# A change to a kernel

A Trainium2 kernel in raw Bass. Each change is traced through the code before it is run; then its result is given, and at the end why.

## The kernel

This version passes the check below. Parts that the changes do not touch are left out, as marked.

~~~python
from contextlib import ExitStack
import numpy as np
import concourse.bass as bass
from concourse import mybir
F32 = mybir.dt.float32
F16 = mybir.dt.float16
ACT = mybir.ActivationFunctionType
ALU = mybir.AluOpType
AX = mybir.AxisListType
P = 128
C = 64
S = 64
PX = S * S
# ... lines 14 to 19 left out
Q = 4
GI = 2 * Q
BK = 512
# ... lines 23 to 48 left out
def tower_layout(x, fc0_w, fc0_b, w1r, w1i, w2r, w2i, pw_w):
    x, fc0_w, fc0_b, pw_w, w1r, w1i, w2r, w2i = (
        np.asarray(t) for t in (x, fc0_w, fc0_b, pw_w, w1r, w1i, w2r, w2i))
    B = x.shape[0]
# ... lines 53 to 70 left out
def build(nc, d, B, out):
    NP, NG = B // 2, B // GI
    MB = 16
    NB = B // MB
    with ExitStack() as ctx:
        def sem(name):
            return ctx.enter_context(nc.semaphore(name))
        def sb(name, shape):
            return ctx.enter_context(nc.sbuf_tensor(name, shape, F32))
        spec_in = nc.dram_tensor("spec_in", [2, C, NCH, B, MC], F32, kind="Internal").ap()
        spec_out = nc.dram_tensor("spec_out", [NG, 2, K1, C, GI * M2], F32, kind="Internal").ap()
        y_dram = nc.dram_tensor("y_dram", [NP, P, PX], F32, kind="Internal").ap()
        ident = sb("ident", [P, P])
        fw2 = sb("fw2", [P, 4 * M2])
        fw_halves = sb("fw_halves", [P, 4 * M2])
        fw_half = [fw_halves[:].bitcast(F16)[:, j * 4 * M2:(j + 1) * 4 * M2] for j in range(2)]
# ... lines 87 to 93 left out
        gamma = sb("gamma", [P, 1])
        beta = sb("beta", [P, 1])
        fc0t = sb("fc0t", [P, P])
        fc0b = sb("fc0b", [P, 1])
        scale = sb("scale", [P, 1])
        shift = sb("shift", [P, 1])
        bn = sb("bn", [P, 12])
        stats = sb("stats", [P, NP * 48])
        fc1 = sb("fc1", [P, P])
        fc1b = sb("fc1b", [P, 1])
        fc2 = sb("fc2", [P, 1])
        fc2b = sb("fc2b", [P, 1])
        ARENA = 45800
        arena = sb("arena", [P, ARENA])
        def at(off, *shape, parts=P):
            n = int(np.prod(shape))
            assert off + n <= ARENA, (off, shape)
            v = arena[0:parts, off:off + n]
            if len(shape) == 2:
                v = v.rearrange("p (a b) -> p a b", a=shape[0])
            if len(shape) == 3:
                v = v.rearrange("p (a b c) -> p a b c", a=shape[0], b=shape[1])
# ... lines 116 to 122 stand in the diff
            ("sync", nc.sync), ("tensor", nc.tensor), ("scalar", nc.scalar), ("vector", nc.vector), ("gpsimd", nc.gpsimd))}
        def phase_end(eng, n):
            eng.sem_inc(waited[eng.engine], 1)
            eng.drain().then_inc(phase_done, 1)
            eng.wait_ge(phase_done, ENGINES * n)
            eng.sem_inc(waited[eng.engine], 1)
        const_loaded = sem("const_loaded")
        x0_loaded = [sem("x0_loaded_even"), sem("x0_loaded_odd")]
        rows0_done, rows0_copied, cols0_done, cols0_copied = (
            sem("rows0_done"), sem("rows0_copied"), sem("cols0_done"), sem("cols0_copied"))
        fc0_done, fc0_copied, fw_split = sem("fc0_done"), sem("fc0_copied"), sem("fw_split")
        spec0_stored, pw0_done, pw0_copied = sem("spec0_stored"), sem("pw0_done"), sem("pw0_copied")
        x0 = [at(192 * u, 192) for u in range(2)]
        z0 = [at(384 + 256 * u, 256, parts=96) for u in range(2)]
        v0 = at(1024, B, K1, parts=6 * M2 + 1)
        f0m = at(1024 + B * K1, M2, P, parts=6 * M2 + 1)
        f0c = at(1024 + B * K1 + M2 * P, 4, 96, parts=96)
        g0 = at(1024 + B * K1 + M2 * P + 384, P)
        spec0 = [at(8192 + u * NCH * MB * MC, NCH, MB, CH, M2) for u in range(2)]
        assert 1024 + B * K1 + M2 * P + 512 <= 8192
        def sync_spectrum0(sp):
            loads = [(ident[:], "c_ident"), (fw2[:], "c_fw2"), (gh[:], "c_gh"), (ga[:], "c_ga"),
# ... lines 145 to 152 left out
            for u in range(2):
                half_p = slice(u * C, (u + 1) * C)
                sp.dma_start(fc0b[half_p, :], d["fc0_b"].rearrange("(c a) -> c a", a=1)).then_inc(const_loaded, 16)
                sp.dma_start(fc0t[half_p, C * u:C * u + 3], d["fc0_t"]).then_inc(const_loaded, 16)
                sp.dma_start(pw[half_p, u * C:(u + 1) * C], d["pw_t"][0]).then_inc(const_loaded, 16)
                sp.dma_start(pwb[half_p, :], d["pw_b"][0].rearrange("(c a) -> c a", a=1)).then_inc(const_loaded, 16)
                sp.dma_start(fc1[half_p, :], d["fc1_w"]).then_inc(const_loaded, 16)
            sp.dma_start(fc1b[:], d["fc1_b"].rearrange("(c a) -> c a", a=1)).then_inc(const_loaded, 16)
            sp.dma_start(fc2[:], d["fc2_w"]).then_inc(const_loaded, 16)
            sp.dma_start(fc2b[:], d["fc2_b"].rearrange("(c a) -> c a", a=1).to_broadcast([P, 1])).then_inc(const_loaded, 16)
            with sp.Fori(0, NP // 2) as i:
# ... lines 164 to 167 left out
        def tensor_spectrum0(pe):
# ... lines 169 to 173 left out
            with pe.Fori(0, NP // 2) as i:
# ... lines 175 to 189 left out
            pe.wait_ge(cols0_copied, NP + 2)
            with pe.Fori(0, NB) as t:
                for k in range(M2):
                    pe.wait_ge(fc0_copied, t * M2 + (k + 1))
                    pe.matmul(bank[4 + k % 4][:], f0m[:, k, :],
                              v0[:, bass.ds(t * MB, MB), :].rearrange("p b k -> p (b k)"),
                              start=True, stop=True).then_inc(fc0_done, 1)
        def vector_spectrum0(dve):
# ... lines 198 to 202 left out
            for u in range(2):
                half_p = slice(u * C, (u + 1) * C)
                dve.tensor_copy(wst[half_p, :], bank[0][half_p, u * C:(u + 1) * C]).then_inc(pw0_copied, 1)
            dve.tensor_tensor(pwb[:], bank[1][:, 0:1], pwb[:], ALU.add).then_inc(pw0_copied, 1)
            dve.tensor_copy(fw_half[0], fw2[:]).then_inc(fw_split, 1)
            dve.wait_ge(fw_split, 1)
            dve.tensor_tensor(fw_half[1], fw2[:], fw_half[0], ALU.subtract).then_inc(fw_split, 1)
            with dve.Fori(0, NP // 2) as i:
                for u in range(2):
# ... lines 212 to 214 left out
                    dve.tensor_scalar(v0[0:96, bass.ds(i * 4 + 2 * u, 2), :].rearrange("p b k -> p (b k)"),
                                      bank[2 + u][0:96, 0:2 * K1], 1.0, None, ALU.mult).then_inc(cols0_copied, 1)
            with dve.Fori(0, NB // 2 if NB > 1 else 1) as t:
# ... lines 218 to 249 left out
        def sync_mix(sp, l, first):
# ... lines 251 to 267 left out
            with sp.Fori(0, IT - 1) as i:
# ... lines 269 to 273 left out
            for u in range(2):
                half_p = slice(u * C, (u + 1) * C)
                for dst, name in ((gamma, "gamma"), (beta, "beta")):
                    sp.dma_start(dst[half_p, :], d[name][l].rearrange("(c a) -> c a", a=1)).then_inc(layer_loaded, 16)
                if not first:
                    sp.dma_start(wst[half_p, :], d["pw_t"][l]).then_inc(layer_loaded, 16)
                    sp.dma_start(pwb[half_p, :], d["pw_b"][l].rearrange("(c a) -> c a", a=1)).then_inc(layer_loaded, 16)
# ... lines 281 to 283 left out
            sp.sem_inc(waited[sp.engine], 1)
        def tensor_mix(pe, l, first):
            if first:
                pe.sem_inc(mix_free, 2)
            with pe.Fori(0, IT) as i:
                for u in range(2):
# ... lines 290 to 294 left out
                    for j in range(8):
                        by = mixed_by_act if j % 2 == 0 else mixed_by_dve
                        pe.wait_ge(by, n * 4 + (4 * u + j // 2 + 1))
                        pe.sem_inc(waited[pe.engine], 1)
# ... lines 299 to 310 left out
        def scalar_mix(act, l, first):
            if first:
# ... lines 313 to 315 left out
            with act.Fori(0, IT) as i:
# ... lines 317 to 326 left out
        def vector_mix(dve, l, first):
            if first:
                dve.sem_inc(mixed_by_dve, 4)
            with dve.Fori(0, IT) as i:
                for u in range(2):
                    n = l * NCH + i * 2
                    dve.wait_ge(s_loaded[u], (l * IT + i) * 32 + 32)
                    dve.sem_inc(waited[dve.engine], 1)
# ... lines 335 to 352 left out
        hin = [[at((2 * u + par) * PX, PX) for par in range(2)] for u in range(2)]
        yout = [at((4 + u) * PX, PX) for u in range(2)]
        O1 = 6 * PX
        grp = at(O1, C, GI, M2, parts=2 * K1)
        O1 += C * GI * M2
        prs = [at(O1 + u * M2 * P, M2, P, parts=2 * K1) for u in range(2)]
# ... lines 359 to 362 left out
        a2 = [at(O1 + par * RP * C, RP, C) for par in range(2)]
        O1 += 2 * RP * C
        st = [at(O1 + u * 48, 48) for u in range(2)]
        CHAN = (slice(0, C), slice(C, P))
        FREQ = (slice(C, P), slice(0, C))
        h_zeroed, filled = sem("h_zeroed"), sem("filled")
        def sync_inverse(sp, l, first):
            if first:
# ... lines 371 to 377 left out
            def load_pair(g, q):
                u = q % 2
                for v in range(2):
                    px = slice(v * 2048, (v + 1) * 2048)
                    sp.wait_ge(y_done, ((l * NG + g) * Q + q) * 8 + (4 * v + 4))
                    for par in range(2):
                        if first:
                            sp.dma_start(hin[u][par][C * par:C * par + 3, px],
                                         d["x_pair"][g * Q + q, 3 * par:3 * par + 3, px]).then_inc(in_loaded[u][v], 16)
                        else:
                            sp.dma_start(hin[u][par][CHAN[par], px],
                                         y_dram[g * Q + q, CHAN[par], px]).then_inc(in_loaded[u][v], 16)
            load_group(0)
            if first:
                sp.wait_ge(h_zeroed, 4)
            with sp.Fori(0, NG - 1) as g:
# ... lines 394 to 399 left out
        def gpsimd_inverse(pool, l, first):
            with pool.Fori(0, NG) as g:
                G = l * NG + g
                for q in range(Q):
                    pool.wait_ge(rows_done, (G * Q + q) * 4 + 4)
                    pool.wait_ge(grp_loaded, G * 16 + 16)
                    pool.sem_inc(waited[pool.engine], 1)
                    for par in range(2):
                        pool.tensor_copy(prs[q % 2][:, :, par * C:(par + 1) * C],
                                         grp[:, :, par * Q + q, :].rearrange("p c k -> p k c")).then_inc(pair_ready, 1)
                pool.wait_ge(pair_ready, G * (2 * Q) + 2 * Q)
                pool.sem_inc(waited[pool.engine], 1)
                pool.sem_inc(grp_free, 1)
        def tensor_inverse(pe, l, first):
            if first:
                pe.sem_inc(rows_done, 8)
                pe.sem_inc(y_done, 16)
            def rows(n, q, t):
# ... lines 418 to 420 left out
                pe.sem_inc(waited[pe.engine], 1)
                for k in range(4):
                    for par in range(2):
                        mm = pe.matmul(bank[t % 2][CHAN[par], k * P:(k + 1) * P], prs[q % 2][:, 4 * t + k, par * C:(par + 1) * C],
                                       ga[:, par * P:(par + 1) * P], start=True, stop=True)
# ... lines 426 to 434 left out
            def columns(n, q, t):
# ... lines 436 to 441 left out
                pe.sem_inc(waited[pe.engine], 1)
# ... lines 443 to 448 left out
            def group(G, last):
                for q in range(Q):
                    n = G * Q + q
                    for t in range(8):
                        columns(n, q, t)
                        if q < Q - 1 or not last:
                            if t < 4:
                                rows(n + 1, (q + 1) % Q, t)
                            else:
                                turn(n + 1, (q + 1) % Q, 2 * t - 8)
                                turn(n + 1, (q + 1) % Q, 2 * t - 7)
            for t in range(4):
                rows(l * (NG * Q), 0, t)
# ... lines 462 to 464 left out
            pe.sem_inc(waited[pe.engine], 1)
            with pe.Fori(0, NG - 1) as g:
                group(l * NG + g, False)
            group(l * NG + (NG - 1), True)
            pe.wait_ge(bn_step, l * BN_STEPS + 2)
            pe.wait_ge(y_copied, (l + 1) * (NP * 8) + 4)
# ... lines 471 to 474 left out
        def scalar_inverse(act, l, first):
            if first:
                act.sem_inc(y_copied, 4)
                act.sem_inc(h_ready, 8 * NP)
            def gelu(G, q, s):
                u, par = q % 2, s % 2
                if first:
                    return
                if s % 4 == 0:
                    act.wait_ge(in_loaded[u][s // 4], G * 64 + (q // 2 * 32 + 32))
                    act.sem_inc(waited[act.engine], 1)
                h = hin[u][par][CHAN[par], s // 2 * 1024:(s // 2 + 1) * 1024]
                act.activation(h, h, ACT.Gelu, bias=shift[CHAN[par], :], scale=scale[CHAN[par], :]).then_inc(h_ready, 1)
            def y_out(n, G, g, q, t):
                u = q % 2
                if t == 0:
                    act.wait_ge(y_stored[u], G * 32 + (q // 2 * 16 + 16))
                    act.wait_ge(y_seen, n * 8 + 8)
                act.wait_ge(y_done, n * 8 + (t + 17))
                act.activation(yout[u][:, t * BK:(t + 1) * BK], bank[4 + t % 4][:], ACT.Identity,
                               bias=pwb[:]).then_inc(y_copied, 1)
# ... lines 496 to 498 left out
            def group(G, g, last):
                for q in range(Q):
                    n = G * Q + q
                    for t in range(8):
                        y_out(n, G, g, q, t)
                        if t < 4:
                            gelu(G, q, t + 4)
                        elif q < Q - 1:
                            gelu(G, q + 1, t - 4)
                        elif not last:
                            gelu(G + 1, 0, t - 4)
            for par in range(2):
                act.activation(a2[par][CHAN[par]], wst[CHAN[par], :].unsqueeze(1).to_broadcast([C, RP, C]),
                               ACT.Copy).then_inc(filled, 1)
            for s in range(4):
                gelu(l * NG, 0, s)
            with act.Fori(0, NG - 1) as g:
                group(l * NG + g, g, False)
            group(l * NG + (NG - 1), NG - 1, True)
# ... lines 518 to 520 left out
            act.sem_inc(waited[act.engine], 1)
            act.activation(bn[:, 6:7], bn[:, 5:6], ACT.Sqrt).then_inc(bn_root, 1)
        def vector_inverse(dve, l, first):
            if first:
# ... lines 525 to 528 left out
            def rows(n, q, t):
# ... lines 530 to 532 left out
                if t == 3:
                    dve.wait_ge(rows_copied, n * 5 + 6)
                    dve.sem_inc(waited[dve.engine], 1)
                    dve.tensor_copy(a1[q % 2][:, S:S + 2, :], a1[q % 2][:, 0:2, :]).then_inc(rows_copied, 1)
            def turn(n, q, t):
                dve.wait_ge(turn_done, n * 8 + (t + 1))
                dve.wait_ge(y_done, n * 8 + (t + 9))
                for par in range(2):
                    c = dve.tensor_copy(a2[par][FREQ[par], 4 * t:4 * t + 4, :],
                                        bank[2 + t % 2][FREQ[par], :].rearrange("p (a b) -> p a b", a=4)[:, :, CHAN[par]])
                c.then_inc(turn_copied, 1)
            def moments(n, g, q, t):
# ... lines 545 to 548 left out
                s = dve.bn_stats(st[u][:, 6 * t:6 * t + 6], yout[u][:, t * BK:(t + 1) * BK])
                s.then_inc(y_seen, 1)
                if t == 7:
                    dve.wait_ge(y_seen, n * 8 + 24)
                    dve.tensor_scalar(stats[:, bass.ds((g * Q + q) * 48, 48)], st[u], 1.0, None,
                                      ALU.mult).then_inc(stat_kept, 1)
            def group(G, g, last):
                for q in range(Q):
                    n = G * Q + q
                    for t in range(8):
                        if q < Q - 1 or not last:
                            if t < 4:
                                rows(n + 1, (q + 1) % Q, t)
                            else:
                                turn(n + 1, (q + 1) % Q, 2 * t - 8)
                                turn(n + 1, (q + 1) % Q, 2 * t - 7)
                        moments(n, g, q, t)
            if first:
                for u in range(2):
                    for par in range(2):
                        dve.memset(hin[u][par][CHAN[par]], 0.0).then_inc(h_zeroed, 1)
            for u in range(2):
                for par in range(2):
                    dve.tensor_copy(hin[u][par][FREQ[par]].rearrange("p (a b) -> p a b", a=RP),
                                    fb2[FREQ[par], :].unsqueeze(1).to_broadcast([C, RP, P])).then_inc(filled, 1)
            for t in range(4):
                rows(l * (NG * Q), 0, t)
            for t in range(8):
                turn(l * (NG * Q), 0, t)
            with dve.Fori(0, NG - 1) as g:
                group(l * NG + g, g, False)
            group(l * NG + (NG - 1), NG - 1, True)
            base = l * BN_STEPS
            dve.wait_ge(stat_kept, (l + 1) * NP + 2)
            dve.sem_inc(waited[dve.engine], 1)
# ... lines 584 to 587 left out
            dve.tensor_tensor(bn[:, 3:4], bn[:, 0:1], bank[0][:, 0:1], ALU.subtract).then_inc(bn_step, 1)
            dve.wait_ge(bn_step, base + 3)
            dve.scalar_tensor_tensor(out=bn[:, 4:5], in0=bn[:, 3:4], scalar=bn[:, 3:4], in1=bn[:, 1:2],
                                     op0=ALU.mult, op1=ALU.add).then_inc(bn_step, 1)
            dve.wait_ge(bn_sum, l * 2 + 2)
            dve.tensor_scalar(bn[:, 5:6], bank[1][:, 0:1], EPS, None, ALU.add).then_inc(bn_step, 1)
# ... lines 594 to 600 left out
            dve.tensor_tensor(shift[:], beta[:], bn[:, 8:9], ALU.subtract).then_inc(stat_taken, 1)
            dve.wait_ge(stat_taken, l + 1)
            dve.sem_inc(waited[dve.engine], 1)
# ... lines 604 to 608 left out
        hf = [at(q * PX, PX) for q in range(Q)]
        FO = Q * PX
        HT_AT = FO + 6144 + 8192
        ht_hi = [at(HT_AT + u * BK, BK).bitcast(F16)[:, 0:BK] for u in range(4)]
        ht_lo = [at(HT_AT + u * BK, BK).bitcast(F16)[:, BK:2 * BK] for u in range(4)]
# ... lines 614 to 616 left out
        t2 = [at(FO + 5120 + u * BK, 4, P) for u in range(2)]
        xs = [at(FO + 6144 + u * 4096, 2, NCH, 2, MC) for u in range(2)]
        def sync_forward(sp, lf, first):
            with sp.Fori(0, NG) as g:
                F = lf * NG + g
                for q in range(Q):
                    sp.wait_ge(ht_done, (F * Q + q) * 8 + 8)
                    sp.dma_start(hf[q], y_dram[g * Q + q]).then_inc(f_loaded[q], 16)
        def tensor_forward(pe, lf):
            def turn(n, q, t):
                pe.wait_ge(f_ready, n * 8 + (t + 1))
                pe.wait_ge(ht_copied, n * 8 + (t + 1))
                for k in range(4):
                    mm = pe.transpose(turn_bank[t % 4][:, k * P:(k + 1) * P], hf[q][:, (4 * t + k) * P:(4 * t + k + 1) * P], ident[:])
# ... lines 631 to 642 left out
            def turn_rows(n, q, t):
# ... lines 644 to 646 left out
                for k in range(4):
                    mm = pe.transpose(bank[4][:, k * P:(k + 1) * P],
                                      t1[q % 2][:, 8 * t + 2 * k:8 * t + 2 * k + 2, :].rearrange("p m h -> p (m h)"), ident[:])
                mm.then_inc(ft_done, 1)
            def rows(n, t):
# ... lines 652 to 654 left out
                for k in range(4):
                    mm = pe.matmul(bank[6][:, (t % 2) * 256 + k * 64:(t % 2) * 256 + (k + 1) * 64], t2[t % 2][:, k, :],
                                   gh[:], start=True, stop=True)
                mm.then_inc(fr_done, 1)
            def group(F, first):
                for q in range(Q):
                    n = F * Q + q
                    before = q > 0 or not first
                    for t in range(8):
                        turn(n, q, t)
                        if t > 1:
                            columns(n, t - 2)
                        elif before:
                            columns(n - 1, 6 + t)
                        if before and 3 <= t < 7:
                            turn_rows(n - 1, (q - 1) % Q, t - 3)
                        if before and 4 <= t < 8:
                            rows(n - 1, t - 4)
            group(lf * NG, True)
            with pe.Fori(1, NG) as g:
                group(lf * NG + g, False)
            n = lf * NP + (NP - 1)
            columns(n, 6)
            columns(n, 7)
            for t in range(5):
                if t < 4:
                    turn_rows(n, Q - 1, t)
                if t > 0:
                    rows(n, t - 1)
        def scalar_forward(act, lf, first_time):
            def gelu(F, q, v):
                if v == 0:
                    act.wait_ge(f_loaded[q], F * 16 + 16)
                    act.sem_inc(waited[act.engine], 1)
                x = hf[q][:, v * BK:(v + 1) * BK]
                act.activation(x, x, ACT.Gelu, bias=shift[:], scale=scale[:]).then_inc(f_ready, 1)
# ... lines 691 to 693 left out
            def t2_copy(n, t):
                act.wait_ge(ft_done, n * 4 + (t + 1))
                act.activation(t2[t % 2].rearrange("p a b -> p (a b)"), bank[4][:], ACT.Copy).then_inc(ft_copied, 1)
            def store(n_last, b0, v):
                act.wait_ge(fr_copied, n_last * 2 + 3)
                for ri in range(2):
                    for par in range(2):
                        act.dma_start(spec_in[ri, :, :, bass.ds(b0 + (par * Q + 2 * v), 2), :],
                                      xs[v][par * C:(par + 1) * C, ri]).then_inc(spec_stored[v], 16)
            def group(F, g, first, last):
                for q in range(Q):
                    n = F * Q + q
                    for t in range(8):
                        ht_cast(n, t)
                        if (q > 0 or not first) and 3 <= t < 7:
                            t2_copy(n - 1, t - 3)
                        if q < Q - 1:
                            gelu(F, q + 1, t)
                        elif not last:
                            gelu(F + 1, 0, t)
                    if q == 3:
                        store(n - 2, g * GI, 0)
                    if q == 1 and not first:
                        store(n - 2, g * GI - GI, 1)
            for v in range(8):
                gelu(lf * NG, 0, v)
            group(lf * NG, 0, True, False)
            if NG > 2:
                with act.Fori(1, NG - 1) as g:
                    group(lf * NG + g, g, False, False)
            group(lf * NG + (NG - 1), NG - 1, False, True)
            n = lf * NP + (NP - 1)
# ... lines 726 to 730 left out
            act.sem_inc(waited[act.engine], 1)
        def vector_forward(dve, lf):
            def ht_copy(n, t):
                dve.wait_ge(ht_high, n * 8 + (t + 1))
                dve.tensor_tensor(ht_lo[t % 4], turn_bank[t % 4][:], ht_hi[t % 4], ALU.subtract).then_inc(ht_copied, 1)
# ... lines 736 to 743 left out
                dve.wait_ge(fr_done, n * 4 + (2 * t + 2))
                for ri in range(2):
                    o = xs[v][:, ri, :, q % 2, :].rearrange("p h (k m) -> p h k m", k=CH)[:, :, :, 8 * t:8 * t + 8]
                    cp = dve.tensor_copy(o, bank[6][:].rearrange("p (m r h k) -> p r h k m", m=8, r=2, h=NCH)[:, ri])
                cp.then_inc(fr_copied, 1)
            def group(F, first):
                for q in range(Q):
                    n = F * Q + q
                    before = q > 0 or not first
                    for t in range(8):
                        ht_copy(n, t)
                        if t == 1 and before:
                            column_copy(n - 1, (q - 1) % Q, 3)
                        if t % 2 == 1 and t > 1:
                            column_copy(n, q, (t - 3) // 2)
                        if before and t in (5, 7):
                            row_copy(n - 1, (q - 1) % Q, (t - 5) // 2)
            group(lf * NG, True)
            with dve.Fori(1, NG) as g:
                group(lf * NG + g, False)
            n = lf * NP + (NP - 1)
            column_copy(n, Q - 1, 3)
# ... lines 766 to 898 stand in the diff
        HD, HEADS, MEM = 32, 4, 4
        HID = HEADS * HD
        E0, E1 = 8, 16
        h_tok = at(0, NT, C)
        x_tok = at(NT * C, NT, C)
        o_tok = at(2 * NT * C, NT, C)
        sq = at(3 * NT * C, NT, C)
        TO = 4 * NT * C
        red = at(TO, 8, NT); TO += 8 * NT
        wqkv = at(TO, 3 * HID, parts=C); TO += 3 * HID
        w_out = at(TO, C); TO += C
        gpre_b = at(TO, C); TO += C
        gout_b = at(TO, C); TO += C
        bout_b = at(TO, C); TO += C
        memk = at(TO, MEM); TO += MEM
        memk_max = at(TO, 4); TO += 4
        headmask = at(TO, HID); TO += HID
        wg = [at(TO, E0, parts=C), at(TO + E0, E1, parts=C)]; TO += E0 + E1
        bg_b = [at(TO, E0), at(TO + E0, E1)]; TO += E0 + E1
        w1 = [at(TO, E0 * 2, P, parts=C + 1), at(TO + E0 * 2 * P, E1, P, parts=C + 1)]; TO += 2 * E0 * 2 * P
        w2 = [at(TO, 16, C), at(TO + 16 * C, 16, C)]; TO += 32 * C
        b2 = [at(TO, C, parts=E0), at(TO + C, C, parts=E1)]; TO += 2 * C
        wqT, wkT, wvT, woT = (at(TO + i * C, C, parts=C) for i in range(4)); TO += 4 * C
        wqk0 = at(TO, 2, parts=C); TO += 2
        bqk0_b = at(TO, 2); TO += 2
        bq_c, bk_c = at(TO, 1, parts=C), at(TO + 1, 1, parts=C); TO += 2
# ... lines 925 to 927 left out
        xTs = [at(TO + u * BK, BK, parts=C) for u in range(2)]; TO += 2 * BK
# ... lines 929 to 940 left out
        def sync_load_tokens(sp):
            load = lambda dst, src: sp.dma_start(dst, src).then_inc(tok_loaded, 16)
            row = lambda name: d[name].rearrange("(a c) -> a c", a=1)
            load(h_tok, tok.rearrange("a (r x) -> (a r) x", r=GI).rearrange("(t p) c -> p t c", p=P))
# ... lines 945 to 971 left out
        def vector_norm(dve, k, src, dst):
            base = k * NLN
            dve.tensor_reduce(red[:, 0, :], src, AX.X, ALU.add).then_inc(ln_step, 1)
# ... lines 975 to 977 left out
            dve.tensor_tensor(dst, src, over_c(red[:, 1, :]), ALU.add).then_inc(ln_step, 1)
# ... lines 979 to 981 left out
            dve.tensor_reduce(red[:, 2, :], sq, AX.X, ALU.add).then_inc(ln_step, 1)
            dve.wait_ge(ln_step, base + LN["sumsq"])
            dve.tensor_scalar(red[:, 3, :], red[:, 2, :], 1.0 / C, EPS, ALU.mult, ALU.add).then_inc(ln_step, 1)
# ... lines 985 to 993 left out
        def vector_rms(dve, k, src):
# ... lines 995 to 997 left out
            dve.tensor_reduce(red[:, 2, :], sq, AX.X, ALU.add).then_inc(rms_step, 1)
# ... lines 999 to 1008 left out
        A, NA = steps("xr", "xn", "turn", "xT", "proj", "k_max", "k_top", "k_sub", "k_exp", "k_sum", "k_inv", "kT", "kT_copy",
                      "ctx", "ctx_scale", "ctx_mask", "q_max", "q_sub", "q_exp", "q_sum", "q_inv", "q_scale", "q_norm",
# ... lines 1011 to 1013 left out
        def lanes(*shape, parts=P):
            n, start = int(np.prod(shape)), next_free[0]
            next_free[0] += 2 * n
            return [at(start + u * n, *shape, parts=parts) for u in range(2)]
# ... lines 1018 to 1021 left out
        kTs = lanes(GI, HID, parts=C + MEM)
# ... lines 1023 to 1025 left out
        qT = lanes(BK)
        attT = lanes(BK)
        SCALE = HD ** -0.5
        def tensor_attention(pe):
            with pe.Fori(0, TG // 2) as r:
                def at_(u, s):
                    pe.wait_ge(attn_step[u], r * NA + A[s])
                    pe.sem_inc(waited[pe.engine], 1)
                for u in range(2):
                    at_(u, "xn")
                    for t in range(4):
                        mm = pe.transpose(lane_bank[u][0][0:C, t * P:(t + 1) * P], xgs[u][:, t, :], ident[:])
# ... lines 1038 to 1047 left out
                for u in range(2):
                    at_(u, "k_inv")
                    for b in range(GI):
                        mm = pe.transpose(lane_bank[u][3 * (b // 4)][0:C + MEM, b % 4 * HID:(b % 4 + 1) * HID], ke[u][:, b, :], ident[:])
# ... lines 1052 to 1058 left out
                for u in range(2):
                    at_(u, "q_norm")
                    for t in range(4):
                        mm = pe.transpose(lane_bank[u][1][:, t * P:(t + 1) * P], qs[u][:, t, :], ident[:])
# ... lines 1063 to 1073 left out
        def scalar_attention(act):
            with act.Fori(0, TG // 2) as r:
# ... lines 1076 to 1096 left out
        def vector_attention(dve):
# ... lines 1098 to 1103 left out
            with dve.Fori(0, TG // 2) as r:
# ... lines 1105 to 1109 left out
                for u in range(2):
                    dve.wait_ge(attn_step[u], r * NA + 1)
                    then(u, dve.tensor_tensor(xgs[u], x_tok[:, bass.ds(r * 8 + 4 * u, 4), :],
                                           red[:, 7, bass.ds(r * 8 + 4 * u, 4)].unsqueeze(2).to_broadcast([P, 4, C]), ALU.mult))
# ... lines 1114 to 1124 left out
                for u in range(2):
                    at_(u, "k_top")
                    dve.tensor_tensor(ke[u][:, :, C:C + MEM], memk.unsqueeze(1).to_broadcast([P, GI, MEM]),
                                      kst[u][:, 1, :].unsqueeze(2).to_broadcast([P, GI, MEM]), ALU.subtract)
                    then(u, dve.tensor_tensor(ke[u][:, :, 0:C], k_of(u), kst[u][:, 1, :].unsqueeze(2).to_broadcast([P, GI, C]), ALU.subtract))
                for u in range(2):
                    at_(u, "k_exp")
                    then(u, dve.tensor_reduce(kst[u][:, 2, :], ke[u], AX.X, ALU.add))
# ... lines 1133 to 1135 left out
                for u in range(2):
                    at_(u, "ctx")
# ... lines 1138 to 1147 left out
                for u in range(2):
                    at_(u, "q_max")
                    then(u, dve.tensor_tensor(qs_of(u), q_of(u), qst[u][:, 0, :].unsqueeze(2).to_broadcast([P, 16, HD]), ALU.subtract))
                for u in range(2):
                    at_(u, "q_exp")
                    then(u, dve.tensor_reduce(qst[u][:, 1, :], qs_of(u), AX.X, ALU.add))
# ... lines 1154 to 1162 left out
                for u in range(2):
                    at_(u, "out")
                    then(u, dve.tensor_tensor(o_tok[:, bass.ds(r * 8 + 4 * u, 4), :], lane_bank[u][0][:, 0:4 * C].rearrange("p (t c) -> p t c", t=4),
                                           row4(bout_b), ALU.add))
# ... lines 1167 to 1172 left out
            dve.tensor_tensor(o_tok, o_tok, x_tok, ALU.add).then_inc(attn_end, 1)
            dve.wait_ge(attn_end, 3)
            dve.tensor_tensor(h_tok, h_tok, o_tok, ALU.add).then_inc(attn_end, 1)
# ... lines 1176 to 1178 left out
        G, NGS = steps("xg", "turn", "xT", "gate", "score")
# ... lines 1180 to 1185 left out
        hid = [at(W + i * BK, BK) for i in range(4)]; W += 4 * BK
        x_st = [at(W + i * 4 * (C + 1), 4, C + 1) for i in range(2)]; W += 8 * (C + 1)
        x_sc = [at(W + i * 4 * (C + 1), 4, C + 1) for i in range(2)]; W += 8 * (C + 1)
        xeT = [at(W + i * BK, BK, parts=C + 1) for i in range(2)]; W += 2 * BK
        c_st = [at(W + i * 4 * E1, 4, E1) for i in range(2)]; W += 8 * E1
        combT = at(W, BK, parts=E1); W += BK
        yT = at(W, BK, parts=C); W += BK
# ... lines 1193 to 1197 left out
        def tensor_gate(pe, m):
            with pe.Fori(0, TG) as g:
                def at_(s):
                    pe.wait_ge(gate_step, (m * TG + g) * NGS + G[s])
                    pe.sem_inc(waited[pe.engine], 1)
                at_("xg")
                for t in range(4):
                    mm = pe.transpose(bank[0][0:C, t * P:(t + 1) * P], xg[:, t, :], ident[:])
# ... lines 1206 to 1210 left out
        def scalar_gate(act, m):
            with act.Fori(0, TG) as g:
                act.wait_ge(gate_step, (m * TG + g) * NGS + G["turn"])
                act.activation(xT, bank[0][0:C, :], ACT.Copy).then_inc(gate_step, 1)
        def vector_gate(dve, m):
            with dve.Fori(0, TG) as g:
                base = (m * TG + g) * NGS
                dve.wait_ge(gate_step, base + 1)
                dve.tensor_scalar(xg, x_tok[:, bass.ds(g * 4, 4), :], 1.0, None, ALU.mult).then_inc(gate_step, 1)
                dve.wait_ge(gate_step, base + G["gate"])
                dve.tensor_tensor(score[:, bass.ds(g * 4, 4), 0:ME[m]], bank[1][:, 0:4 * ME[m]].rearrange("p (t e) -> p t e", t=4),
                                  row4(bg_b[m], 4, ME[m]), ALU.add).then_inc(gate_step, 1)
        def vector_top2(dve, m):
            E = ME[m]
# ... lines 1225 to 1272 left out
        def tensor_experts(pe, m):
# ... lines 1274 to 1281 left out
            E, H = ME[m], HT[m]
            with loop as r:
                gb, hb, eb = before(r)
                def held():
                    pe.sem_inc(waited[pe.engine], 1)
# ... lines 1287 to 1293 left out
                def hidden(i):
                    pe.wait_ge(x_copied, eb + (i // H + 3))
                    pe.wait_ge(relu_done[i % 2], hb // 2 + (i // 2 + 1))
                    held()
                    pe.matmul(bank[2 + i % 4][:], w1[m][:, i % HN, :], xeT[i // H % 2], start=True, stop=True).then_inc(hid_done, 1)
                def second(i):
                    if i % HN == 0:
                        pe.wait_ge(ysum_copied, gb + (i // HN + 1))
                    pe.wait_ge(relu_done[i % 2], hb // 2 + (i // 2 + 3))
                    held()
                    pe.matmul(bank[6][0:C, :], w2[m][:, i % HN, :], hid[i % 4], start=(i % HN == 0), stop=False).then_inc(ex_used, 1)
                def bias(u):
                    pe.wait_ge(c_copied, gb + (u + 1))
                    held()
                    pe.matmul(bank[6][0:C, :], b2[m], combT[0:E], start=False, stop=True).then_inc(y_sum, 1)
                def turn_comb(u):
                    pe.wait_ge(staged, gb + (u + 1))
                    pe.wait_ge(ysum_taken, gb + (u + 1))
# ... lines 1312 to 1315 left out
                def turn_y(u):
                    pe.wait_ge(ysum_copied, gb + (u + 2))
# ... lines 1318 to 1337 left out
        def scalar_experts(act, m):
# ... lines 1339 to 1343 left out
            E, H = ME[m], HT[m]
            with loop as r:
                gb, hb, eb = before(r)
# ... lines 1347 to 1350 left out
                def copy_y(u):
                    act.wait_ge(ysum_turned, gb + (u + 1))
                    act.wait_ge(y_sum, gb + (u + 2))
# ... lines 1354 to 1366 left out
        def vector_experts(dve, m):
# ... lines 1368 to 1374 left out
            E, H = ME[m], HT[m]
            with loop as r:
                gb, hb, eb = before(r)
                def stage(u):
                    dve.wait_ge(c_turned, gb + (u + 1))
                    dve.tensor_scalar(x_st[u][:, :, 0:C], x_tok[:, bass.ds(r * 8 + 4 * u, 4), :], 1.0, None, ALU.mult)
                    dve.tensor_scalar(c_st[u][:, :, 0:E], comb[:, bass.ds(r * 8 + 4 * u, 4), 0:E], 1.0, None, ALU.mult).then_inc(staged, 1)
                def scale_x(e):
                    u = e // E
                    if e % E == 0:
                        dve.wait_ge(staged, gb + (u + 1))
# ... lines 1386 to 1388 left out
                def copy_comb(u):
                    dve.wait_ge(y_sum, gb + (u + 1))
                    dve.wait_ge(c_turned, gb + (u + 3))
                    dve.tensor_scalar(combT[0:E], bank[7][0:E, :], 1.0, None, ALU.mult).then_inc(c_copied, 1)
                def take_y(u):
                    dve.wait_ge(ysum_turned, gb + (u + 2))
# ... lines 1395 to 1412 left out
        F, NF = steps("xg", "turn", "xT", "proj", "qT", "kT", "v", "zero_sum", "zero_test", "mask", "score", "s_max", "s_sub", "s_exp",
# ... lines 1414 to 1424 left out
        def tensor_self(pe):
            with pe.Fori(0, TG // 2) as r:
                def at_(u, s):
                    pe.wait_ge(self_step[u], r * NF + F[s])
                    pe.sem_inc(waited[pe.engine], 1)
# ... lines 1430 to 1465 left out
        def scalar_self(act):
            with act.Fori(0, TG // 2) as r:
# ... lines 1468 to 1471 left out
                for u in range(2):
                    at_(u, "proj")
                    act.activation(qT1[u], lane_bank[u][1][0:C, :], ACT.Identity, bias=bq_c).then_inc(self_step[u], 1)
# ... lines 1475 to 1562 left out
        def tail_vector(dve):
# ... lines 1564 to 1566 left out
            for m in range(2):
# ... lines 1568 to 1576 left out
                if m == 0:
                    dve.tensor_tensor(h_tok, h_tok, o_tok, ALU.add).then_inc(fin_step, 1)
                    dve.wait_ge(fin_step, 1)
            dve.tensor_tensor(x_tok, x_tok, o_tok, ALU.add).then_inc(fin_step, 1)
# ... lines 1581 to 1584 left out
            dve.tensor_tensor(o_tok, o_tok, row4(beta_b, NT), ALU.add).then_inc(fin_step, 1)
            dve.wait_ge(fin_step, 4)
            dve.tensor_tensor(h_tok, h_tok, o_tok, ALU.add).then_inc(fin_step, 2)
# ... lines 1588 to 1590 left out
        def _(sp):
# ... lines 1592 to 1608 left out
        def _(pe):
# ... lines 1610 to 1627 left out
        def _(act):
# ... lines 1629 to 1648 left out
        def _(dve):
# ... lines 1650 to 1669 left out
        def _(pool):
# ... lines 1671 to 1684 left out
def kernel(x, **inputs):
# ... lines 1686 to 1704 left out
    E, H, _ = W1.shape
# ... lines 1706 to 1723 left out
    B = x.shape[0]
# ... lines 1725 to 1728 left out
~~~

## The check

Each version is built for the chip and then run in the instruction-level simulator with its race detector on. The run must end, and the outputs must be finite and agree with the reference within bounds. A version can fail by a data race, a semaphore race, a deadlock, NaN or inf, wrong values, a read of memory that it has not written, or a refusal by the build. The simulator fills memory that was never written with NaN and refuses most reads of bytes that still belong to an earlier tile.

## Change 1, to the kernel above

~~~diff
--- before.py
+++ after.py
@@ -116,7 +116,8 @@
             if len(shape) == 4:
                 v = v.rearrange("p (a b c e) -> p a b c e", a=shape[0], b=shape[1], c=shape[2])
             return v
-        bank = [ctx.enter_context(nc.psum_tensor(f"bank{i}", [P, BK], F32)) for i in range(8)]
+        banks = ctx.enter_context(nc.psum_tensor("bank", [P, 8, BK], F32))
+        bank = [banks[:, i, :] for i in range(8)]
         phase_done = sem("phase_done")
         zeroed = sem("zeroed")
         waited = {e.engine: sem(f"waited_{n}") for n, e in (
@@ -766,133 +767,90 @@
             for t in range(2):
                 row_copy(n, Q - 1, t)
         e_loaded = [sem(f"e_loaded{i}") for i in range(Q)]
-        e_ready, fc1_done, fc1_gelu, g_split, fc2_used = (
-            sem("e_ready"), sem("fc1_done"), sem("fc1_gelu"), sem("g_split"), sem("fc2_used"))
-        fc2_ready, fc2_copied, fc2_summed, tok_ready, tok_stored, tok_free = (
-            sem("fc2_ready"), sem("fc2_copied"), sem("fc2_summed"), sem("tok_ready"), sem("tok_stored"), sem("tok_free"))
-        g_high = sem("g_high")
-        NB_G = 4
-        NB_S = 6
+        e_ready, fc1_done, fc1_gelu, fc2_used = sem("e_ready"), sem("fc1_done"), sem("fc1_gelu"), sem("fc2_used")
+        fc2_ready, tok_ready, tok_stored = sem("fc2_ready"), sem("tok_ready"), sem("tok_stored")
+        NB_G = 8
+        NB_F = 3
         HO = FO
-        gb = [at(HO + u * BK, BK) for u in range(NB_G)]
-        HO += NB_G * BK
-        g_hi = [at(HO + u * BK, BK).bitcast(F16)[:, 0:BK] for u in range(NB_S)]
-        g_lo = [at(HO + u * BK, BK).bitcast(F16)[:, BK:2 * BK] for u in range(NB_S)]
-        HO += NB_S * BK
+        gb = [at(HO + u * 2 * BK, 2 * BK) for u in range(NB_G)]
+        HO += NB_G * 2 * BK
+        win = at(HO, 63)
+        HO += 64
+        tokb = [at(HO + u * BK, BK) for u in range(2)]
         RG = GI * 8
-        win = [at(HO + u * 96, 96).bitcast(F16) for u in range(2)]
-        HO += 192
-        w_hi, w_lo = at(HO, 1).bitcast(F16)[:, 0:1], at(HO + 1, 1).bitcast(F16)[:, 0:1]
-        w_rest = at(HO + 2, 1)
-        fold = at(HO + 4, C)
-        HO += 4 + C
-        fsum = at(HO, BK)
-        tokb = at(HO + BK, BK, parts=RG)
-        TB = 16
-        LAG = 4
-        FIRSTS = Q * TB
+        TB = 8
+        STEPS = Q * TB
+        LAG = 3
         def sync_head(sp):
-            with sp.Fori(0, NG) as g:
+            for g in range(NG):
                 for q in range(Q):
-                    sp.wait_ge(fc1_done, (g * Q + q) * TB + TB)
+                    if g > 0:
+                        sp.wait_ge(fc1_done, (g - 1) * STEPS + q * TB + TB)
                     sp.dma_start(hf[q], y_dram[g * Q + q]).then_inc(e_loaded[q], 16)
-        def chunk(i):
-            q, t = i // TB, i % TB
-            return q, t, ((t // 8) * Q + q) * 8 + t % 8
         def tensor_head(pe):
-            pe.sem_inc(fc1_done, TB * Q)
-            pe.sem_inc(fc2_used, NB_S)
-            pe.wait_ge(fc2_ready, 6)
-            def first(g, i):
-                q, t, _ = chunk(i)
-                par, tt = t // 8, t % 8
-                if t == 0:
-                    pe.wait_ge(e_ready, (g * Q + q) * 2 + 2)
-                pe.wait_ge(fc1_gelu, g * FIRSTS + (i + 1))
-                pe.matmul(bank[i % 4][:], fc1[par * C:(par + 1) * C, :], hf[q][par * C:(par + 1) * C, tt * BK:(tt + 1) * BK],
-                          start=True, stop=True).then_inc(fc1_done, 1)
-            def second(g, i):
-                _, _, r = chunk(i)
-                pe.wait_ge(g_split, g * FIRSTS + (i + 1 + NB_G))
-                w = win[(r + 1) % 2]
-                a = RG - 1 - r + (r + 1) % 2
-                pe.matmul(bank[6][:], w[:, a:a + P], g_hi[i % NB_S], start=(i == 0), stop=False)
-                pe.matmul(bank[6][:], w[:, a:a + P], g_lo[i % NB_S], start=False, stop=(i == FIRSTS - 1)).then_inc(fc2_used, 1)
-            with pe.Fori(0, NG) as g:
-                for i in range(FIRSTS + LAG):
-                    if i < FIRSTS:
-                        first(g, i)
-                    if i >= LAG:
-                        if i == LAG:
-                            pe.wait_ge(fc2_copied, g + 1)
-                        second(g, i - LAG)
-                pe.wait_ge(fc2_copied, g + 2)
-                pe.wait_ge(tok_ready, g + 1)
-                pe.matmul(bank[7][0:RG, :], fold, fsum, start=True, stop=True).then_inc(fc2_summed, 1)
+            pe.wait_ge(fc2_ready, 2)
+            def first(n):
+                g, q, t = n // STEPS, n // TB % Q, n % TB
+                pe.wait_ge(e_ready, (g * Q + q) * 2 + t // 4 + 1)
+                if n >= NB_F:
+                    pe.wait_ge(fc1_gelu, n - NB_F + 1)
+                for par in range(2):
+                    half_p = slice(par * C, (par + 1) * C)
+                    mm = pe.matmul(bank[2 * (n % NB_F) + par], fc1[half_p, :], hf[q][half_p, t * BK:(t + 1) * BK],
+                                   start=True, stop=True)
+                mm.then_inc(fc1_done, 1)
+            def second(n):
+                g, w = n // STEPS, n % STEPS // 2
+                pe.wait_ge(fc1_gelu, n + 2)
+                if w == 0 and g > 1:
+                    pe.wait_ge(tok_ready, g - 1)
+                for j in range(4):
+                    par, t2 = j // 2, j % 2
+                    mm = pe.matmul(bank[6 + g % 2][32 * j:32 * j + 32, :], win[:, 31 - w:63 - w],
+                                   gb[(n + t2) % NB_G][:, par * BK:(par + 1) * BK], start=(w == 0), stop=(w == 15),
+                                   tile_position=(0, 32 * j))
+                mm.then_inc(fc2_used, 1)
+            for n in range(NG * STEPS + LAG):
+                if n < NG * STEPS:
+                    first(n)
+                if n % 2 == 1 and n >= LAG:
+                    second(n - LAG)
         def scalar_head(act):
-            act.sem_inc(fc1_gelu, 4)
-            def gelu(G, q, v):
+            def gelu(n, v):
+                g, q = n // Q, n % Q
                 if v == 0:
-                    act.wait_ge(e_loaded[q], G * 16 + 16)
-                    act.sem_inc(waited[act.engine], 1)
+                    act.wait_ge(e_loaded[q], g * 16 + 16)
                 x = hf[q][:, v * 2048:(v + 1) * 2048]
                 act.activation(x, x, ACT.Gelu, bias=shift[:], scale=scale[:]).then_inc(e_ready, 1)
-            def hidden(g, i):
-                act.wait_ge(fc1_done, g * FIRSTS + (i + TB * Q + 1))
-                act.wait_ge(g_split, g * FIRSTS + (i + 1))
-                act.activation(gb[i % NB_G], bank[i % 4][:], ACT.Gelu, bias=fc1b[:]).then_inc(fc1_gelu, 1)
-            def group(g, last):
-                for i in range(FIRSTS):
-                    hidden(g, i)
-                    q, t = i // TB, i % TB
-                    if t in (4, 10) and (q < Q - 1 or not last):
-                        v = (t - 4) // 6
-                        if q < Q - 1:
-                            gelu(g, q + 1, v)
-                        else:
-                            gelu(g + 1, 0, v)
+            def hidden(n):
+                act.wait_ge(fc1_done, n + 1)
+                if n >= NB_G:
+                    act.wait_ge(fc2_used, (n - NB_G) // 2 + 1)
+                k = n % NB_F
+                act.activation(gb[n % NB_G], banks[:, 2 * k:2 * k + 2, :].rearrange("p a b -> p (a b)"), ACT.Gelu,
+                               bias=fc1b[:]).then_inc(fc1_gelu, 1)
             for v in range(2):
-                gelu(0, 0, v)
-            with act.Fori(0, NG - 1) as g:
-                group(g, False)
-            group(NG - 1, True)
+                gelu(0, v)
+            for n in range(NG * STEPS):
+                hidden(n)
+                if n % TB in (2, 5) and n // TB + 1 < NP:
+                    gelu(n // TB + 1, (n % TB - 2) // 3)
         def vector_head(dve):
-            dve.sem_inc(g_split, NB_G)
-            dve.sem_inc(fc2_copied, 1)
-            dve.sem_inc(tok_ready, 1)
-            for u in range(2):
-                dve.memset(win[u], 0.0).then_inc(fc2_ready, 1)
-            dve.tensor_copy(w_hi, fc2[:]).then_inc(fc2_ready, 1)
-            dve.wait_ge(fc2_ready, 3)
-            dve.tensor_tensor(w_rest, fc2[:], w_hi, ALU.subtract).then_inc(fc2_ready, 1)
-            dve.wait_ge(fc2_ready, 4)
-            dve.tensor_copy(w_lo, w_rest).then_inc(fc2_ready, 1)
-            dve.wait_ge(fc2_ready, 5)
-            dve.tensor_tensor(fold, ident[:, 0:C], ident[:, C:P], ALU.add)
-            for u in range(2):
-                dve.tensor_copy(win[u][:, RG - 1 + u:RG + u], w_hi)
-                c = dve.tensor_copy(win[u][:, 2 * RG - 1 + u:2 * RG + u], w_lo)
-            c.then_inc(fc2_ready, 1)
-            with dve.Fori(0, NG) as g:
-                for i in range(FIRSTS):
-                    dve.wait_ge(fc1_gelu, g * FIRSTS + (i + 5))
-                    dve.wait_ge(fc2_used, g * FIRSTS + (i + 1))
-                    dve.tensor_copy(g_hi[i % NB_S], gb[i % NB_G]).then_inc(g_high, 1)
-                    dve.wait_ge(g_high, g * FIRSTS + (i + 1))
-                    dve.tensor_tensor(g_lo[i % NB_S], gb[i % NB_G], g_hi[i % NB_S], ALU.subtract).then_inc(g_split, 1)
-                dve.wait_ge(fc2_used, g * FIRSTS + (FIRSTS + NB_S))
-                dve.tensor_copy(fsum, bank[6][:]).then_inc(fc2_copied, 1)
-                dve.wait_ge(fc2_summed, g + 1)
-                dve.wait_ge(tok_free, g + 1)
-                dve.tensor_scalar(tokb, bank[7][0:RG, :], fc2b[0:RG], None, ALU.add).then_inc(tok_ready, 1)
+            dve.memset(win, 0.0).then_inc(fc2_ready, 1)
+            dve.wait_ge(fc2_ready, 1)
+            dve.tensor_copy(win[:, 31:32], fc2[:]).then_inc(fc2_ready, 1)
+            for g in range(NG):
+                dve.wait_ge(fc2_used, g * (STEPS // 2) + STEPS // 2)
+                if g > 1:
+                    dve.wait_ge(tok_stored, (g - 1) * 64)
+                dve.tensor_scalar(tokb[g % 2], bank[6 + g % 2], fc2b[:], None, ALU.add).then_inc(tok_ready, 1)
         def gpsimd_head(pool, tok):
-            pool.sem_inc(tok_free, 1)
-            with pool.Fori(0, NG) as g:
-                pool.wait_ge(tok_ready, g + 2)
-                pool.dma_start(tok[bass.ds(g * RG, RG), :], tokb).then_inc(tok_stored, 16)
-                pool.wait_ge(tok_stored, g * 16 + 16)
-                pool.sem_inc(tok_free, 1)
-            pool.wait_ge(tok_stored, NG * 16)
+            rows = tok.rearrange("(g a w t) x -> g a t w x", g=NG, a=2, t=2)
+            for g in range(NG):
+                pool.wait_ge(tok_ready, g + 1)
+                for j in range(4):
+                    pool.dma_start(rows[g, j // 2, j % 2], tokb[g % 2][32 * j:32 * j + 16, :]).then_inc(tok_stored, 16)
+            pool.wait_ge(tok_stored, NG * 64)
         tok = nc.dram_tensor("tok", [B * S, S], F32, kind="Internal").ap().rearrange("(a r) x -> a (r x)", r=GI)
         NT = B * S // P
         TG = NT // 4
~~~

### Trace

1. The diff, hunk by hunk.
- Eight PSUM tensors become one `banks` of `[P, 8, BK]`; `bank[i]` is now a view.
- Head semaphores `g_split`, `g_high`, `fc2_copied`, `fc2_summed` and `tok_free` go.
- Head buffers become `gb` (8 × 1024 words), `win` (63) and `tokb` (2 × 512, all partitions). `TB` is 8, `STEPS` 32, `NB_F` 3.
- `sync_head`: unrolled loads into `hf[q]`, waits renumbered.
- `tensor_head`: fc1 writes bank pairs 0 to 5, fc2 writes banks 6 and 7 in four column tiles.
- `scalar_head`: one Gelu over two banks.
- `vector_head`: `win` is built from fp32 `fc2`, and there is one evacuation per group.
- `gpsimd_head`: four stores per group. Both per-group and final waits on `tok_stored` are gone.

2. Is the bank view sound? BK is 512 fp32, or 2048 bytes, so `banks[:, i, :]` is exactly bank i. `bank[4][:]` and `bank[2 + u][0:96, 0:2 * K1]` index a two-dimensional view as before. Uses in left-out lines cannot be checked.

3. Space: `hf` takes 4 × 4096 = 16384 words, `gb` 8192, `win` 64 and `tokb` 1024. The total is 25664 words against ARENA 45800, so it fits.

4. fc1 matmuls, n=0: banks 0 and 1, K=64 from partitions 0 and 64. These are different row tiles, but each has its own bank, so the row-tile collision in the Trainium skill's PSUM page does not arise. At n=3, k=0 again: `pe.wait_ge(fc1_gelu, 1)` means hidden(0) has read banks 0 and 1. At n=31, the wait is 29, hidden(28), and 28%3 = 31%3 = 1. The pair reuse is ordered. `mm.then_inc` sits on the second matmul, and matmuls complete in program order per the TensorE page.

5. Input halves: n=0 needs `e_ready` 1 and n=4 needs 2. For n=8, pair 1, the need is 3, supplied by `gelu(1, 0)` after hidden(2); n=12 needs 4, supplied after hidden(5). The reload of `hf[q]` at g=1 waits `fc1_done` ≥ q*8+8, so all eight chunks of the old pair were consumed. For g=2, q=3 the wait is 32+24+8 = 64. This agrees with one increment per n.

6. Gelu over two banks: `banks[:, 2k:2k+2, :]` merges into 1024 contiguous words, below ScalarE's PSUM limit of 4K. Its output is `gb`, also 1024. The advanced page permits one read across several banks.

7. `gb` reuse: hidden(8) waits `fc2_used` ≥ 1, which is second(0), the user of gb[0] and gb[1]. hidden(9) waits 1 as well; hidden(10) waits 2, second(2). In `tensor_head`, second runs at odd n on n-3: 0, 2, 4 and so on. The loop ends at NG*32+3, whose last odd n is NG*32+1, giving second(NG*32-2). The count is 16 per group.

8. Can the rings deadlock? PE at n=11 first waits gelu ≥ 9, hidden(8), which needs second(0), issued at n=3. second(8) then waits gelu ≥ 10, hidden(9), which needs only second(0). Every wait points backwards, so the rings progress.

9. fc2 window: column m of `win[:, 31 - w:63 - w]` is nonzero where 31-w+m = 31, so m = w. w=0 gives 31:63 and w=15 gives 16:48, both inside 63. Rows 32j+16 to 32j+31 receive zeros. `win` is cleared, then filled after `fc2_ready` 1, and PE waits for 2.
 `start=(w == 0)` is used once for each j. The clearing region is bank × quadrant, and each j owns one quadrant, so no group erases another. All four use K=128 with one row position, so the row-tile rule is not touched.

10. Evacuation: at g=0 VectorE waits `fc2_used` ≥ 16 and reads bank 6 while PE writes bank 7. At g=2 PE waits `tok_ready` ≥ 1, meaning bank 6 has been read. Different banks, so no collision.

11. Row mapping: the old row was par*32 + q*8 + tt. The new `(g a w t)` gives a*32 + 2w + t with 2w+t = q*8+tt, a=j//2 and t=j%2. They agree. Each store has 16 rows of 512 on both sides.

12. Is `tokb` reuse ordered? For g=2, VectorE waits `tok_stored` ≥ 64 before rewriting `tokb[0]`. Pool issues group 0 after `tok_ready` 1 and group 1 after `tok_ready` 2, with no wait on `tok_stored` between. Up to eight DMAs can be in flight, worth 128. The sum 64 can be met by a mixture, such as 60 from group 0 and 4 from group 1. The DMA page warns of exactly this for DMAs in flight that share a semaphore, and says completion is not FIFO. So `tokb[0]` may be overwritten while group 0's store still reads it. This needs NG > 2, and B is not printed.

13. Who waits for the last stores? Removed: `pool.wait_ge(tok_stored, NG * 16)`. In the new head the only wait on `tok_stored` is VectorE's, reaching at most (NG-2)*64, so the last two groups are never waited for there. With NG=2 nothing is waited for at all.

14. Does anything printed close it? `phase_end` does `eng.drain().then_inc(phase_done, 1)`. The DMA page names the completion semaphore as the only order for a DMA's data. `sync_load_tokens` begins directly with `load(h_tok, tok...)`, reading all of `tok` on another queue. The callers are left out but unchanged. If they held the former total NG*16, it would fall short of NG*64. The stores into `tok` and the load from it are therefore unordered on the printed lines, for any NG.

15. Weighing: arithmetic, windows, banks and progress hold. Two orderings are missing. The load of `tok` against Pool's last stores lacks any order at every size, so it ranks first. The shared `tok_stored` count needs a third group and could instead be named a semaphore race. The forecast is failure with a data race on `tok` in DRAM, with the semaphore race as the main alternative.

Verdict before the run: it fails with a data race (chance of passing: 9 in 100).

### Result

The version failed with a semaphore race.

~~~text
SemaphoreRace: DVE (I-16661) waits for semaphore $185 tok_stored >= 64, which can be met by Pool (I-17965) (incremented it to 16), Pool (I-17966) (incremented it to 32), Pool (I-17967) (incremented it to 48), Pool (I-17968) (incremented it to 64) and also by Pool (I-17970) (incremented it to 80), Pool (I-17971) (incremented it to 96), Pool (I-17972) (incremented it to 112), Pool (I-17973) (incremented it to 128): on hardware the wait may pass after either.
~~~

## Trying a fix

Step 12 found it: DVE's wait for `tok_stored` >= 64 counts Pool's I-17965 to I-17968, group 0, yet I-17970 to I-17973, group 1, may fill it. Pool must wait for each group's full total, which also supplies step 13's missing last wait.

~~~diff
--- before.py
+++ after.py
@@ -851,4 +851,5 @@
                 for j in range(4):
                     pool.dma_start(rows[g, j // 2, j % 2], tokb[g % 2][32 * j:32 * j + 16, :]).then_inc(tok_stored, 16)
+                pool.wait_ge(tok_stored, (g + 1) * 64)
             pool.wait_ge(tok_stored, NG * 64)
         tok = nc.dram_tensor("tok", [B * S, S], F32, kind="Internal").ap().rearrange("(a r) x -> a (r x)", r=GI)
~~~

Group 1's increments now come after the 64 that DVE's wait counts, and so on for each later group. The last wait, `NG * 64`, stands before the head ends, so the stores into `tok` land before Pool can report its phase done. No cycle arises: the added wait is only for Pool's own stores, already issued. The remaining risk is a fault the race hid, in the four column tiles or in left-out uses of the bank views. Chance of passing: 86 in 100.

The patched version passed the check.

The run confirms that the wait after each group closes the reported race; the patched version was not run on a chip. "step 13's missing last wait" is false: the failing version already ended `gpsimd_head` with `pool.wait_ge(tok_stored, NG * 64)`, which the patch now repeats. The patch cures the fault but adds more order than needed: stores of consecutive groups no longer overlap, though VectorE can still fill the other `tokb`. "Pool must wait" is too strong: one semaphore for each of the two `tokb` buffers would also order the reuse.

## Why change 1 failed

The Trainium skill's DMA page gives the rule: a DMA's increment arrives as separate engine completions, so each slot in flight should have its own semaphore. Group 1's increments were ordered neither after VectorE's wait nor after group 0's increments; either order would have made the shared count safe. It reports stale data on trn2 from such counting; here a chip could store wrong tokens, a harm that was not run. Before the change, `pool.wait_ge(tok_stored, g * 16 + 16)` before `pool.sem_inc(tok_free, 1)` protected the buffer.

The trace in hindsight. Step 12 had the reported fault, with the right counts of 64 and 128, but step 15 ranked it below a race that does not exist. Steps 1, 13 and 14 assume that Pool's final wait was removed. The diff removes `pool.wait_ge(tok_stored, NG * 16)` and adds `pool.wait_ge(tok_stored, NG * 64)` at the end of the new `gpsimd_head`. Four stores of 16 per group over NG groups give exactly NG*64, so that wait needs every increment and cannot be met early. It holds Pool until all stores have landed. That the load of `tok` comes after it rests on the phase barrier, whose calls stand in left-out lines. Reading the last added line of the function would have shown the wait.

The claim that only VectorE waits on `tok_stored` is false for the same reason. The alleged race on `tok` was thus absent from the failing version on this ground, and the patched version keeps that final wait. With it closed, step 12 was the only open finding, and step 15 itself named it a possible semaphore race. The message names VectorE's wait for 64, which the code issues at g=2, and this settles the condition NG > 2.

To carry over. When DMAs share a semaphore, check whether a partial wait can be filled by increments that it does not count and that are ordered neither after the wait nor after the increments it counts. Before calling a removed wait missing, read the added block to its last line.
